# A change to a kernel

A Trainium2 kernel in raw Bass. Each change is traced through the code before it is run; then its result is given, and at the end why.

## The inputs

The reference program's inputs, by name, type and shape:

~~~text
L0_attn_hidden_states: float32 [4, 512, 1024]
L0_attn_W_in: float32 [4096, 1024]
L0_attn_conv_w: float32 [2048, 4]
L0_attn_conv_b: float32 [2048]
L0_attn_Wx: float32 [96, 2048]
L0_attn_dt_ln_w: float32 [64]
L0_attn_b_ln_w: float32 [16]
L0_attn_c_ln_w: float32 [16]
L0_attn_Wdt: float32 [2048, 64]
L0_attn_dt_bias: float32 [2048]
L0_attn_A: float32 [2048, 16]
L0_attn_D_param: float32 [2048]
L0_attn_W_out: float32 [1024, 2048]
L0_ffn_W: float32 [1024, 1024]
L0_ffn_b: float32 [1024]
L0_ffn_A: float32 [64, 1024]
L0_ffn_B: float32 [1024, 64]
L0_ffn_gate_w: float32 [4, 1024]
L0_ffn_gate_b: float32 [4]
~~~

## The kernel

This version passes the check below. Parts that the changes do not touch are left out, as marked.

~~~python
from contextlib import ExitStack
import concourse.bass as bass
from concourse import mybir
F32 = mybir.dt.float32
F32R = mybir.dt.float32r
ALU = mybir.AluOpType
ACT = mybir.ActivationFunctionType
AX = mybir.AxisListType
P = 128
MIXER_EPS = 1e-6
LN_EPS = 1e-5
LORA_RANKS = (8, 16, 32, 64)
SOFTPLUS_CAP = 30.0
NSEQ, T, H, D, N, R = 4, 512, 1024, 2048, 16, 64
TT, HT, DT = T // P, H // P, D // P
GT = 4
NG = DT // GT
S = R + 2 * N
KC = 4
NR = len(LORA_RANKS)
WK = 4
IN_HEAD = range(DT)
def low_of(b, k):
    return ("x_low" if b else "x_first", (b, k))
UNITS = [(b, g, n) for b in range(NSEQ) for g in range(NG) for n in range(N)]
PER_SEQ = NG * N
BANKS, SCRATCH, RAW, SPLIT = 3, 4, 4, 4
DECAYS, TURNED, DRIVES = 3, 2, 3
ADDED = TT - 1
GATES_BEFORE = (4, 16, 8, 4)
TURN_FIRST, ADD_FIRST = 30, 4
ENGINES = ("PE", "DVE", "ACT", "POOL", "SP")
class Once:
    def __init__(self, engine):
        self.engine, self.reached = engine, {}
    def wait_ge(self, semaphore, value):
        if self.reached.get(id(semaphore), 0) < value:
            self.engine.wait_ge(semaphore, value)
            self.reached[id(semaphore)] = value
class Plan:
    DELAY = {"PE": 0.25, "DVE": 0.13, "ACT": 0.13, "POOL": 0.15, "SP": 2.0}
    def __init__(self):
        self.pieces, self.work = {}, {e: [] for e in ENGINES}
        self.count, self.total = {}, {}
        self.pools = {"bank": BANKS, "scratch": SCRATCH, "raw": RAW, "split": SPLIT}
        self.place, self.before, self.prior = {}, {}, {}
        self.weights = []
    def put(self, engine, due, us, stage, key, needs=(), take=(), give=(), spare=0, kb=0):
        assert (stage, key) not in self.pieces, (stage, key)
        self.pieces[stage, key] = dict(engine=engine, due=due, us=us, name=(stage, key), needs=list(needs), take=list(take),
                                       give=list(give), spare=spare, kb=kb, order=len(self.pieces))
    def arrange(self):
        def e_of(name):
            return self.pieces[name]["engine"]
# ... lines 55 to 116 left out
def make_plan():
    plan = Plan()
    put = plan.put
    uses = {}
    def raw_weight(what, due, last, kb=256):
        n = uses[what] = uses.get(what, 0) + 1
        w = (what, n)
        plan.weights.append(dict(kind="raw", what=what, free=last, key=w))
        put("SP", due, 0.35, "raw_load", ("raw", w), take=[("raw", w)], kb=kb)
        return w
# ... lines 127 to 139 left out
    def split_product(stage, key, tile, due, needs, scratch):
        source, s = (lambda k: ("x1_low", (key[0], k))) if stage == "f_mm" else (lambda k: low_of(key[0], k)), key[0]
        for k in range(HT):
            if k % WK == 0:
                w, there = split_weight((tile, k // WK), due + k * 0.3, (stage, (*key, k + WK - 1)))
            put("PE", due + k * 0.3, 0.69, stage, (*key, k), [there, source(k), *(needs if k == 0 else [(stage, (*key, k - 1))])],
                take=[("bank", (stage, key))] if k == 0 else scratch if k == HT - 1 else [],
                give=[("split", w)] if k % WK == WK - 1 else [], spare=1 if k == 0 else 0)
    def products(b):
        return [(stage, (b, j, HT - 1)) for stage in ("u_mm", "g_mm") for j in range(DT)]
    def u_job(b, j, due):
        key = (b, j)
        split_product("u_mm", key, j, due, [], [("scratch", ("u", key))])
        put("ACT", due + 3, 0.69, "u_tap", key, [("u_mm", (b, j, HT - 1)), ("taps", 0)])
        put("DVE", due + 3.5, 2.18, "u_conv", key, [("u_tap", key)])
        put("ACT", due + 4, 0.53, "u_tanh", key, [("u_conv", key)])
        put("DVE", due + 4.5, 0.585, "u_silu", key, [("u_tanh", key)] + ([("o_mm", (b - 2, h, DT - 1)) for h in range(HT)] if b > 1 else []),
            give=[("bank", ("u_mm", key)), ("scratch", ("u", key))])
        return 8 * 0.69
    def g_job(b, j, due):
        key = (b, j)
        split_product("g_mm", key, DT + j, due, [], [("scratch", ("g", key))])
        put("ACT", due + 3, 0.5, "g_tanh", key, [("g_mm", (b, j, HT - 1))])
        put("DVE", due + 3.5, 0.57, "g_silu", key, [("g_tanh", key)], give=[("bank", ("g_mm", key))])
        put("SP", due + 4, 0.35, "g_store", key, [("g_silu", key)], give=[("scratch", ("g", key))], kb=256)
        return 8 * 0.69
    def ssm_job(b, due):
        whole = [("u_silu", (b, j)) for j in range(DT)]
        ws = [raw_weight(("w_x", i), due - 6, ("ssm_mm", (b, TT - 1)), 192) for i in range(DT // WK)]
        for tt in range(TT):
            put("PE", due + tt * 0.1, 3.6, "ssm_mm", (b, tt), whole + [("raw_load", ("raw", w)) for w in ws] if tt == 0 else
                [("ssm_mm", (b, tt - 1))], take=[("bank", ("ssm_mm", b))] if tt == 0 else [],
                give=[("raw", w) for w in ws] if tt == TT - 1 else [])
        put("ACT", due + 0.4, 0.5, "ssm_copy", b, [("ssm_mm", (b, TT - 1))] + ([("ssm_turn_b", b - 1)] if b else []) + (
            [("route_mask", b - 2)] if b > 1 else []), give=[("bank", ("ssm_mm", b))])
        put("DVE", due + 0.5, 3.0, "ssm_stat", b, [("ssm_copy", b)] + ([("ssm_turn_dt", b - 1)] if b else []) + (
            [("route_turn", b - 2)] if b > 1 else []))
        put("ACT", due + 0.6, 2.8, "ssm_sqrt", b, [("ssm_stat", b)])
        put("DVE", due + 0.7, 4.5, "ssm_norm", b, [("ssm_sqrt", b)])
        put("PE", due + 0.8, 0.45, "ssm_turn_dt", b, [("ssm_norm", b)], take=[("bank", ("ssm_turn_dt", b))])
        put("PE", due + 0.8, 0.45, "ssm_turn_b", b, [("ssm_norm", b)],
            take=[("bank", ("ssm_turn_b", b)), ("scratch", ("b_cols", b))])
        put("ACT", due + 0.9, 0.67, "dt_cols", b, [("ssm_turn_dt", b)] + ([("delta_mm", (b - 1, NG - 1, t)) for t in range(GT)] if b else []),
            give=[("bank", ("ssm_turn_dt", b))])
        put("ACT", due + 1.0, 0.67, "b_cols", b, [("ssm_turn_b", b)], give=[("bank", ("ssm_turn_b", b))])
        put("SP", due + 1, 0.35, "b_store", b, [("b_cols", b)], give=[("scratch", ("b_cols", b))], kb=32)
        return TT * 3.6 + 1.0
    def delta_job(b, g, half, due):
        tiles, old = (2 * half, 2 * half + 1), []
        if (b, g) >= (0, 2):
            b0, g0 = (b, g - 2) if g >= 2 else (b - 1, g + 2)
            old = [("decay", (UNITS.index((b0, g0, N - 1)), t)) for t in tiles] + [("du", (b0, g0))]
        beside = [("scan", (UNITS.index((b, g - 1, 4 * half + 1)), 0))] if g else []
        for t in tiles:
            key = (b, g, t)
            put("PE", due, 1.0, "delta_mm", key, [("dt_cols", b), *old, *beside, *[("delta_mm", (b, g, t - 1))] * (t % 2)],
                take=[("bank", ("delta_mm", (b, g, x))) for x in tiles] if t % 2 == 0 else [])
            put("DVE", due + 0.6, 0.645, "d_min", key, [("delta_mm", key), *old])
        put("ACT", due + 0.9, 2.3, "d_exp", (b, g, half), [("d_min", (b, g, t)) for t in tiles])
        put("ACT", due + 0.9, 2.6, "d_ln", (b, g, half), [("d_exp", (b, g, half))])
        for t in tiles:
            put("DVE", due + 1.2, 0.655, "d_max", (b, g, t), [("d_ln", (b, g, half))], give=[("bank", ("delta_mm", (b, g, t)))])
    def y_job(b, g, t, due):
        key, last = (b, g, t), UNITS.index((b, g, N - 1))
        put("SP", due - 3, 0.35, "g_load", key, [("g_store", (b, g * GT + t)), ("drive", last)],
            take=[("scratch", ("y", key))], spare=1, kb=256)
        put("PE", due, 0.45, "y_turn", key, [("add", (last, tt)) for tt in range(ADDED)] + [("sum", last)],
            take=[("bank", ("y_turn", key))])
        put("DVE", due + 0.3, 0.655, "y_skip", key, [("y_turn", key), ("du", (b, g))], give=[("bank", ("y_turn", key))])
        put("POOL", due + 2, 1.23, "y_gate", key, [("g_load", key), ("y_skip", key)], give=[("scratch", ("y", key))])
    def turn_back(name, s, h, due, needs):
        key = (s, h)
        product = ("bank", (name + "_mm", key))
        put("ACT", due, 0.56, name + "_copy", key, needs, give=[product])
        put("PE", due + 1, 0.45, name + "_turn", key, [(name + "_copy", key)], take=[("bank", (name + "_turn", key))],
            give=[("scratch", (name, key))])
        put("DVE", due + 1.5, 0.585, name + "_add", key, [(name + "_turn", key), ("rows_load", s)] + (
            [("x1_turn", (s, i)) for i in range(HT)] if name == "f" else []), give=[("bank", (name + "_turn", key))])
        return 0.45
    def out_job(s, h, due):
        key = (s, h)
        for k in range(DT):
            last = ("o_mm", (s, h, k | (WK - 1)))
            if k % WK == 0:
                w = raw_weight(("w_out", h, k // WK), due + 0.4 * k - 4, last)
            put("PE", due + 0.4 * k, 0.86, "o_mm", (s, h, k), [("raw_load", ("raw", w))] + (
                [("o_mm", (s, h, k - 1))] if k else [("y_gate", (s, j // GT, j % GT)) for j in range(DT)]),
                take=[("bank", ("o_mm", key))] if k == 0 else [("scratch", ("o", key))] if k == DT - 1 else [],
                give=[("raw", w)] if k % WK == WK - 1 else [], spare=1 if k == 0 else 0)
        return DT * 0.86 + turn_back("o", s, h, due + 6.5, [("o_mm", (s, h, DT - 1))])
    def ffn_job(s, h, due):
        split_product("f_mm", (s, h), 2 * DT + h, due, [("route_mm", (s, TT - 1))], [])
        put("PE", due + 3, 0.53, "f_lora", (s, h), [("lora_cols", s), ("f_mm", (s, h, HT - 1))], take=[("scratch", ("f", (s, h)))])
        return 8 * 0.69 + 0.53 + turn_back("f", s, h, due + 3.5, [("f_lora", (s, h))])
    def norm(name, s, due):
        added = [("o_add" if name == "ln1" else "f_add", (s, h)) for h in range(HT)]
        for i in range(TT):
            put("DVE", due + 0.1 * i, 1.4, name + "_stats", (s, i), added)
        put("DVE", due + 0.5, 0.3, name + "_var", s, [(name + "_stats", (s, i)) for i in range(TT)] + (
            [("ln1_norm", (s, TT - 1))] if name == "ln2" else [("ln2_norm", (s - 1, TT - 1))] if s else []))
        put("ACT", due + 0.6, 2.8, name + "_sqrt", s, [(name + "_var", s)])
        put("DVE", due + 0.7, 0.5, name + "_shift", s, [(name + "_sqrt", s)])
        for i in range(TT):
            put("ACT", due + 0.8 + 0.1 * i, 1.1, name + "_norm", (s, i), [(name + "_shift", s)])
    def x1_job(s, h, due):
        key = (s, h)
        old = products(s + 1) if s + 1 < NSEQ else [("f_mm", (s - 1, i, HT - 1)) for i in range(HT)]
        put("PE", due, 0.45, "x1_turn", key, [("ln1_norm", (s, TT - 1)), *old], take=[("bank", ("x1_turn", key))])
        put("ACT", due + 0.3, 0.59, "x1_high", key, [("x1_turn", key), *old])
        put("DVE", due + 0.6, 0.585, "x1_low", key, [("x1_high", key)], give=[("bank", ("x1_turn", key))])
        return 0.45
    def route_job(s, due):
        ws = [raw_weight(("route", i), due - 5, ("route_mm", (s, TT - 1)), 136) for i in range(HT // WK)]
        for tt in range(TT):
# ... lines 254 to 268 left out
    def beside(b):
        s, jobs = b - 1, []
        if 0 <= b < NSEQ:
            first = max(GATES_BEFORE[b], 8)
            jobs += [(5.5, lambda due, j=j: g_job(b, j, due)) for j in range(GATES_BEFORE[b], first)]
        if s >= 0:
            jobs += [(14.2, lambda due, h=h: out_job(s, h, due)) for h in range(HT)]
        if 0 <= b < NSEQ:
            jobs += [(5.5, lambda due, j=j: g_job(b, j, due)) for j in range(first, DT)]
        if s >= 0:
            jobs += [(4.0, lambda due: norm("ln1", s, due))]
            jobs += [(0.9, lambda due, h=h: x1_job(s, h, due)) for h in range(HT)]
            jobs += [(16.5, lambda due: route_job(s, due))]
            jobs += [(6.5, lambda due, h=h: ffn_job(s, h, due)) for h in range(HT)]
            jobs += [(0.0, lambda due: norm("ln2", s, due + 6))]
        if b + 1 < NSEQ:
            if b >= 0:
                jobs += [(4.0, lambda due: load_x(b + 1, due))]
            gates = GATES_BEFORE[b + 1] if b >= 0 else 0
            for j in range(DT):
                jobs += [(5.5, lambda due, j=j: u_job(b + 1, j, due))]
                jobs += [(5.5, lambda due, i=i: g_job(b + 1, i, due)) for i in range(j * gates // DT, (j + 1) * gates // DT)]
            jobs += [(20.0, lambda due: ssm_job(b + 1, due))]
            jobs += [(2.0, lambda due, half=half: delta_job(b + 1, 0, half, due)) for half in range(2)]
            jobs += [(5.5, lambda due, j=j: g_job(b + 1, j, due)) for j in range(gates, GATES_BEFORE[b + 1])]
        total, at = sum(cost for cost, _ in jobs), 0.0
        start, steps = (-150, 140) if b < 0 else (4 * PER_SEQ * b, 4 * PER_SEQ - 60)
        for cost, job in jobs:
            job(start + steps * at / total)
            at += cost
    def load_x(b, due):
        old = [("f_mm", (b - 2, h, HT - 1)) for h in range(HT)] if b > 1 else products(0) if b else []
        for k in range(HT):
            put("SP", due - 4 + 0.1 * k, 0.35, "raw_load", ("x", (b, k)), take=[("raw", (b, k))], kb=256)
            put("ACT", due + 0.1 * k, 0.62, "x_high", (b, k), [("raw_load", ("x", (b, k))), *old])
            put("POOL" if b else "DVE", due + 0.1 * k, 1.28 if b else 0.69, *low_of(b, k), [("x_high", (b, k))], give=[("raw", (b, k))])
    load_x(0, -200)
    put("SP", -185, 1.5, "consts", 0)
    put("DVE", -180, 0.5, "taps", 0, [("consts", 0)])
    put("SP", -20, 0.35, "rows_load", 0, kb=2048)
    for b in range(-1, NSEQ + 1):
        beside(b)
    for s in range(NSEQ):
        due = 4 * PER_SEQ * (s + 2) - 40
        put("SP", due, 0.35, "rows_store", s, [("ln2_norm", (s, TT - 1))], kb=2048)
        if s + 1 < NSEQ:
            put("SP", due + 1, 0.35, "rows_load", s + 1, [("rows_store", s)], kb=2048)
    for s, (b, g, n) in enumerate(UNITS):
        q = 4 * s
        put("SP", q - 10, 0.35, "fetch", s, [("b_store", b)] + ([("drive", s - 2)] if s > 1 else []), kb=256)
        if n == 0:
            put("POOL", q - 8.5, 4.95, "du", (b, g), [("d_max", (b, g, t)) for t in range(GT)] +
                [("u_silu", (b, g * GT + t)) for t in range(GT)] + ([("drive", s - 1)] if s else []))
# ... lines 322 to 332 left out
        for tt in range(TT):
# ... lines 334 to 344 left out
def build_mixer_ffn(nc, ins, out):
    x_rows, x_cols = ins["x_rows"], ins["x_cols"]
    plan = make_plan()
    place, before, count = plan.place, plan.before, plan.count
    with ExitStack() as ctx:
        def sbuf(name, shape, dtype=F32):
            return ctx.enter_context(nc.sbuf_tensor(name, shape, dtype))
        def psum(name, shape):
            return ctx.enter_context(nc.psum_tensor(name, shape, F32))
        def sem(name):
            return ctx.enter_context(nc.semaphore(name))
        b_rows_dram = nc.dram_tensor("b_rows", [NSEQ, N, T], F32, kind="Internal").ap()
        split_dram = nc.dram_tensor("w_split", [2 * DT + HT, HT // WK, P, 2, WK * P], F32, kind="Internal").ap()
        gates_dram = nc.dram_tensor("gates", [NSEQ, DT, P, T], F32, kind="Internal").ap()
        rows = sbuf("rows", [P, TT, H])
        cols_high = sbuf("cols_high", [P, HT, T], F32R)
        cols_low = sbuf("cols_low", [P, HT, T], F32R)
        raw = [sbuf(f"w_raw{i}", [P, WK * P]) for i in range(RAW)]
        split = [sbuf(f"w_split{i}", [P, 2, WK * P], F32R) for i in range(SPLIT)]
        chan = [sbuf(f"channels{i}", [P, DT, T]) for i in range(2)]
# ... lines 365 to 369 left out
        scratch = [sbuf(f"scratch{i}", [P, T]) for i in range(SCRATCH)]
# ... lines 371 to 398 left out
        banks = [psum(f"bank{i}", [P, T]) for i in range(BANKS)]
        state_banks = [psum(f"state_t{i}", [P, GT * P]) for i in range(TURNED)]
        decay = [psum(f"decay{i}", [P, T]) for i in range(DECAYS)]
        DMAS = ("raw_load", "w_load", "w_store", "g_store", "g_load", "rows_load", "rows_store", "b_store", "fetch", "consts")
        signal = {stage: sem(f"{stage}_done") for stage in plan.total if stage not in DMAS}
        raw_loaded = [sem(f"raw_loaded{i}") for i in range(RAW)]
        split_loaded = [sem(f"split_loaded{i}") for i in range(SPLIT)]
        split_stored = [sem(f"split_stored{i}") for i in range(SPLIT)]
        gate_stored = [sem(f"gate_stored{i}") for i in range(SCRATCH)]
        gate_loaded = [sem(f"gate_loaded{i}") for i in range(SCRATCH)]
        b_loaded = [sem(f"b_loaded{i}") for i in range(2)]
        rows_loaded, b_stored, out_stored, const_loaded = (
            sem("rows_loaded"), sem("b_stored"), sem("out_stored"), sem("const_loaded"))
        identity_zeroed, identity_made = sem("identity_zeroed"), sem("identity_made")
        vector_chain = sem("vector_chain")
        landed, stores, raised = {}, {}, {}
        for _, stage, key in plan.work["SP"]:
            if stage == "consts":
                continue
# ... lines 418 to 424 left out
                to, by = gate_stored[place["scratch", ("g", key)]], 16
            elif stage == "g_load":
                to, by = gate_loaded[place["scratch", ("y", key)]], 16
            elif stage == "fetch":
                to, by = b_loaded[key % 2], 16
            else:
                to, by = {"rows_load": rows_loaded, "b_store": b_stored, "rows_store": out_stored}[stage], 16
            raised[id(to)] = raised.get(id(to), 0) + by
            landed[stage, key] = (to, raised[id(to)])
        def read(s, tt):
            return done("add", (s, tt)) if tt < ADDED else done("scale", s)
        def done(stage, key):
            return landed[stage, key] if (stage, key) in landed else (signal[stage], count[stage, key])
# ... lines 438 to 443 left out
        CONSTS = 16 * len(consts)
# ... lines 445 to 451 left out
        def k_tiles(slot, cols=P):
            return slot[:, 0:WK * cols].rearrange("p (k m) -> p k m", k=WK)
        block = ctx.enter_context(nc.Block())
        @block.sync
        def _(engine):
            e = Once(engine)
            def load_consts():
                for dst, src in consts:
                    engine.dma_start(dst, src).then_inc(const_loaded, 16)
            for _, stage, key in plan.work["SP"]:
                if stage == "consts":
                    load_consts()
                elif stage == "raw_load":
# ... lines 465 to 478 left out
                        engine.dma_start(k_tiles(slot), ins["w_out"][h][:, i * WK:(i + 1) * WK, :]).then_inc(arrived, 16)
# ... lines 480 to 482 left out
                    else:
                        i = what[0][1]
                        both = k_tiles(slot, R + NR)
                        engine.dma_start(both[:, :, 0:R], ins["lora_a"][:, i * WK:(i + 1) * WK, :]).then_inc(arrived, 16)
                        engine.dma_start(both[:, :, R:R + NR], ins["gate_w"][:, i * WK:(i + 1) * WK, :]).then_inc(arrived, 16)
                elif stage == "w_store":
                    pair = split[place["split", key]]
                    e.wait_ge(*done("w_low", key))
                    engine.dma_start(split_dram[key[0]], pair[:, :, :].bitcast(F32)).then_inc(split_stored[place["split", key]], 16)
                elif stage == "w_load":
                    pair = split[place["split", key]]
# ... lines 494 to 500 left out
                elif stage == "g_store":
                    i = place["scratch", ("g", key)]
                    e.wait_ge(*done("g_silu", key))
                    engine.dma_start(gates_dram[key], scratch[i][:, :]).then_inc(gate_stored[i], 16)
                elif stage == "g_load":
                    b, g, t = key
# ... lines 507 to 511 left out
                elif stage == "b_store":
                    i = place["scratch", ("b_cols", key)]
                    e.wait_ge(*done("b_cols", key))
                    engine.dma_start(b_rows_dram[key, :, :], scratch[i][0:N, :]).then_inc(b_stored, 16)
                elif stage == "fetch":
                    b, g, n = UNITS[key]
                    e.wait_ge(*done("b_store", b))
                    if key > 1:
                        e.wait_ge(*done("drive", key - 2))
                    engine.dma_start(b_bcast[key % 2][:, :], b_rows_dram[b, n, :].partition_broadcast(P)).then_inc(b_loaded[key % 2], 16)
                elif stage == "rows_load":
                    if key:
                        e.wait_ge(*done("rows_store", key - 1))
                    engine.dma_start(rows[:, :, :], x_rows[key].rearrange("(a p) h -> p a h", p=P)).then_inc(rows_loaded, 16)
                elif stage == "rows_store":
                    e.wait_ge(*done("ln2_norm", (key, TT - 1)))
                    engine.dma_start(out[key].rearrange("(a p) h -> p a h", p=P), rows[:, :, :]).then_inc(out_stored, 16)
            for semaphore in [out_stored, b_stored, *gate_stored, *split_stored]:
                if id(semaphore) in raised:
                    e.wait_ge(semaphore, raised[id(semaphore)])
        @block.tensor
        def _(engine):
            e = Once(engine)
            def bank_of(stage, key):
                if before["bank", (stage, key)] is not None:
                    e.wait_ge(*done(*before["bank", (stage, key)]))
                return banks[place["bank", (stage, key)]]
            def turned(bank, tiles):
                for i, tile in enumerate(tiles):
                    last = engine.transpose(bank[0:tile.shape[1], i * P:(i + 1) * P], tile, identity[:, :])
                return last
            e.wait_ge(identity_made, 1)
            for _, stage, key in plan.work["PE"]:
# ... lines 545 to 551 left out
                    turned(state_banks[i % TURNED], [states[:, t, tt * P:(tt + 1) * P] for t in range(GT)]).then_inc(signal["turn"])
                elif stage in ("u_mm", "g_mm", "f_mm"):
                    b, j, k = key
                    bank = banks[place["bank", (stage, (b, j))]]
                    if k == 0:
                        bank_of(stage, (b, j))
                    if k == 0 and stage == "f_mm":
                        e.wait_ge(*done("route_mm", (b, TT - 1)))
                    w = slot_of[stage, (b, j, k | (WK - 1))]
                    e.wait_ge(*done("w_low" if w[1] <= kept_at[w[0]] else "w_load", w))
                    high, low = (k_tiles(split[place["split", w]][:, i, :]) for i in range(2))
                    e.wait_ge(*(done("x1_low", (b, k)) if stage == "f_mm" else done(*low_of(b, k))))
                    first, last = k == 0, k == HT - 1 and stage != "f_mm"
                    engine.matmul(bank[:, :], high[:, k % WK, :], cols_high[:, k, :], start=first, stop=False)
                    engine.matmul(bank[:, :], high[:, k % WK, :], cols_low[:, k, :], start=False, stop=False)
                    engine.matmul(bank[:, :], low[:, k % WK, :], cols_high[:, k, :], start=False, stop=last).then_inc(signal[stage])
                elif stage == "f_lora":
                    h = key[1]
                    half, col = h // (HT // 2), h % (HT // 2) * P
                    bank = banks[place["bank", ("f_mm", key)]]
                    e.wait_ge(*done("lora_cols", key[0]))
                    engine.matmul(bank[:, :], lora_b[half * R:(half + 1) * R, col:col + P],
                                  lora_cols[half * R:(half + 1) * R, :], start=False, stop=True).then_inc(signal["f_lora"])
                elif stage == "o_mm":
                    s, h, k = key
                    bank = banks[place["bank", ("o_mm", (s, h))]]
                    if k == 0:
                        bank_of("o_mm", (s, h))
                        for j in range(DT):
                            e.wait_ge(*done("y_gate", (s, j // GT, j % GT)))
                    w = raw_of["o_mm", (s, h, k | (WK - 1))][0]
                    e.wait_ge(*done("raw_load", ("raw", w)))
                    tile = k_tiles(raw[place["raw", w]])
                    engine.matmul(bank[:, :], tile[:, k % WK, :], chan[s % 2][:, k, :], start=(k == 0),
                                  stop=(k == DT - 1)).then_inc(signal["o_mm"])
                elif stage in ("o_turn", "f_turn"):
                    name = stage[0]
                    bank = bank_of(stage, key)
                    e.wait_ge(*done(name + "_copy", key))
                    cols = scratch[place["scratch", (name, key)]]
                    turned(bank, [cols[:, tt * P:(tt + 1) * P] for tt in range(TT)]).then_inc(signal[stage])
                elif stage == "y_turn":
                    b, g, t = key
                    bank = bank_of(stage, key)
                    for tt in range(ADDED):
                        e.wait_ge(*done("add", (UNITS.index((b, g, N - 1)), tt)))
                    e.wait_ge(*done("sum", UNITS.index((b, g, N - 1))))
                    turned(bank, [y_acc[:, tt, t * P:(t + 1) * P] for tt in range(TT)]).then_inc(signal["y_turn"])
                elif stage == "delta_mm":
# ... lines 601 to 605 left out
                    engine.matmul(bank[:, :], wdt[half * R:(half + 1) * R, col:col + P],
                                  dt_cols[half * R:(half + 1) * R, :], start=True, stop=True).then_inc(signal["delta_mm"])
                elif stage == "ssm_mm":
                    b, tt = key
# ... lines 610 to 615 left out
                    for k in range(DT):
                        w = raw_of["ssm_mm", (b, TT - 1)][k // WK]
                        e.wait_ge(*done("raw_load", ("raw", w)))
                        m = engine.matmul(dst[:, tt, :], chan[b % 2][:, k, tt * P:(tt + 1) * P],
                                          k_tiles(raw[place["raw", w]], S)[:, k % WK, :], start=(k == 0), stop=(k == DT - 1))
# ... lines 621 to 634 left out
                elif stage == "route_mm":
                    s, tt = key
                    C = R + NR
# ... lines 638 to 648 left out
                                              k_tiles(raw[place["raw", w]], C)[:, k % WK, :],
# ... lines 650 to 658 left out
        def _(engine):
            e = Once(engine)
            linked = 0
            for _, stage, key in plan.work["DVE"]:
# ... lines 663 to 703 left out
                elif stage == "u_silu":
# ... lines 705 to 707 left out
                    if b > 1:
                        for h in range(HT):
                            e.wait_ge(*done("o_mm", (b - 2, h, DT - 1)))
                    engine.scalar_tensor_tensor(chan[b % 2][:, j, :], bank[:, :], 1.0, conv[:, :], ALU.add, ALU.mult).then_inc(signal["u_silu"])
                elif stage == "g_silu":
                    bank, gate = banks[place["bank", ("g_mm", key)]], scratch[place["scratch", ("g", key)]]
                    e.wait_ge(*done("g_tanh", key))
                    engine.scalar_tensor_tensor(gate[:, :], gate[:, :], 1.0, bank[:, :], ALU.add, ALU.mult).then_inc(signal["g_silu"])
                elif stage == "d_min":
# ... lines 717 to 719 left out
                    if (b, g) >= (0, 2):
                        b0, g0 = (b, g - 2) if g >= 2 else (b - 1, g + 2)
                        e.wait_ge(*done("decay", (UNITS.index((b0, g0, N - 1)), t)))
                        e.wait_ge(*done("du", (b0, g0)))
                    engine.tensor_scalar(delta[:, g % 2, t, :], bank[:, :], dt_bias[:, j:j + 1], SOFTPLUS_CAP,
# ... lines 725 to 732 left out
                    j = g * GT + t
                    u, bank = chan[b % 2][:, j, :], banks[place["bank", ("y_turn", key)]]
                    e.wait_ge(*done("y_turn", key))
                    e.wait_ge(*done("du", (b, g)))
                    engine.scalar_tensor_tensor(u, u, d_param[:, j:j + 1], bank[:, :], ALU.mult, ALU.add).then_inc(signal["y_skip"])
                elif stage in ("o_add", "f_add"):
                    s, h = key
                    dst = rows[:, :, h * P:(h + 1) * P]
                    e.wait_ge(*done("rows_load", s))
                    e.wait_ge(*done(stage[0] + "_turn", key))
                    if stage == "f_add":
                        for h2 in range(HT):
                            e.wait_ge(*done("x1_turn", (s, h2)))
                    bank = banks[place["bank", (stage[0] + "_turn", key)]]
                    engine.tensor_tensor(dst, bank[:, :].rearrange("p (a q) -> p a q", a=TT), dst, ALU.add).then_inc(signal[stage])
                elif stage in ("ln1_stats", "ln2_stats"):
                    s, tt = key
                    for h in range(HT):
                        e.wait_ge(*done("o_add" if stage == "ln1_stats" else "f_add", (s, h)))
                    for i in range(H // 512):
                        engine.bn_stats(ln_stats[:, tt, i, :], rows[:, tt, i * 512:(i + 1) * 512]).then_inc(vector_chain)
                        linked += 1
                    e.wait_ge(vector_chain, linked)
                    engine.bn_aggr(ln_mv[:, tt, :], ln_stats[:, tt, :, :]).then_inc(signal[stage])
                elif stage in ("ln1_var", "ln2_var"):
# ... lines 758 to 760 left out
                    elif key:
                        e.wait_ge(*done("ln2_norm", (key - 1, TT - 1)))
                    engine.tensor_scalar(ln_rstd[:, :], ln_mv[:, :, 1], LN_EPS, None, ALU.add).then_inc(signal[stage])
                elif stage in ("ln1_shift", "ln2_shift"):
# ... lines 765 to 773 left out
                    engine.tensor_tensor(cols_low[:, k, :], raw[place["raw", key]][:, :], cols_high[:, k, :].bitcast(F32),
                                         ALU.subtract).then_inc(signal["x_first"])
# ... lines 776 to 778 left out
                    engine.tensor_tensor(cols_low[:, h, :], banks[place["bank", ("x1_turn", key)]][:, :],
                                         cols_high[:, h, :].bitcast(F32), ALU.subtract).then_inc(signal["x1_low"])
# ... lines 781 to 868 left out
        def _(engine):
            e = Once(engine)
            def scratch_of(holder):
                prior = before["scratch", holder]
                if prior is not None:
                    e.wait_ge(*done(*prior))
                return scratch[place["scratch", holder]]
            def products_done(b):
                for j in range(DT):
                    e.wait_ge(*done("u_mm", (b, j, HT - 1)))
                    e.wait_ge(*done("g_mm", (b, j, HT - 1)))
            for _, stage, key in plan.work["ACT"]:
# ... lines 881 to 966 left out
                    b, g, half = key
                    e.wait_ge(*done("d_exp", key))
                    for t in (2 * half, 2 * half + 1):
                        m = engine.activation(delta[:, g % 2, t, :], delta[:, g % 2, t, :], ACT.Ln, bias=1.0)
                    m.then_inc(signal["d_ln"])
                elif stage in ("o_copy", "f_copy"):
                    s, h = key
                    cols = scratch_of((stage[0], key))
                    e.wait_ge(*(done("o_mm", (s, h, DT - 1)) if stage == "o_copy" else done("f_lora", key)))
                    bias = 0.0 if stage == "o_copy" else ffn_b[:, h:h + 1]
                    engine.activation(cols[:, :], banks[place["bank", (stage[0] + "_mm", key)]][:, :], ACT.Identity,
                                      bias=bias).then_inc(signal[stage])
                elif stage in ("ln1_norm", "ln2_norm"):
                    s, tt = key
                    e.wait_ge(*done(stage[:3] + "_shift", s))
# ... lines 982 to 986 left out
                elif stage == "x1_high":
                    s, h = key
                    e.wait_ge(*done("x1_turn", key))
                    if s + 1 < NSEQ:
                        products_done(s + 1)
                    else:
                        for h2 in range(HT):
                            e.wait_ge(*done("f_mm", (s - 1, h2, HT - 1)))
                    engine.activation(cols_high[:, h, :], banks[place["bank", ("x1_turn", key)]][:, :], ACT.Copy).then_inc(signal["x1_high"])
                elif stage == "route_copy":
                    C = R + NR
                    e.wait_ge(*done("route_mm", (key, TT - 1)))
                    e.wait_ge(*done("ssm_turn_b", min(key + 1, NSEQ - 1)))
                    if key == NSEQ - 1:
                        e.wait_ge(*done("route_mask", key - 1))
# ... lines 1002 to 1006 left out
                elif stage == "lora_cols":
                    e.wait_ge(*done("route_turn", key))
                    if key:
                        for h in range(HT):
                            e.wait_ge(*done("f_lora", (key - 1, h)))
                    engine.activation(lora_cols[:, :], banks[place["bank", ("route_turn", key)]][:, :], ACT.Copy).then_inc(signal["lora_cols"])
                else:
# ... lines 1014 to 1052 left out
                    engine.tensor_tensor(y, y, gate[:, :], ALU.mult).then_inc(signal["y_gate"])
# ... lines 1054 to 1056 left out
                    engine.tensor_tensor(pair[:, 1, :], raw[place["raw", key]][:, :], pair[:, 0, :].bitcast(F32),
                                         ALU.subtract).then_inc(signal["w_low"])
# ... lines 1059 to 1061 left out
                    engine.tensor_tensor(cols_low[:, k, :], raw[place["raw", key]][:, :], cols_high[:, k, :].bitcast(F32),
                                         ALU.subtract).then_inc(signal["x_low"])
                else:
                    raise AssertionError(stage)
def kernel(**inputs):
# ... lines 1067 to 1069 left out
    P = 128
# ... lines 1071 to 1073 left out
    D = g["L0_attn_W_out"].shape[1]
    R = g["L0_attn_dt_ln_w"].shape[0]
    def lhs_tiles(w):
        m, k = w.shape
        return w.reshape(m // P, P, k // P, P).transpose(0, 3, 2, 1)
    def by_partition(v):
        return np.moveaxis(v.reshape(-1, P, *v.shape[1:]), 0, 1)
    def on_halves(w):
        return np.concatenate(np.split(w, 2, axis=1), axis=0)
# ... lines 1083 to 1086 left out
        "w_out": lhs_tiles(g["L0_attn_W_out"]),
# ... lines 1088 to 1106 left out
    ins = {k[3:]: nc.dram_tensor(k, v.shape, mybir.dt.from_np(v.dtype), kind="ExternalInput").ap()
           for k, v in arrays.items()}
    out = nc.dram_tensor("out", x.shape, F32, kind="ExternalOutput").ap()
# ... lines 1110 to 1113 left out
~~~

## The check

Each version is built for the chip and then run in the instruction-level simulator with its race detector on. The run must end, and the outputs must be finite and agree with the reference within bounds. A version can fail by a data race, a semaphore race, a deadlock, NaN or inf, wrong values, a read of memory that it has not written, or a refusal by the build. The simulator fills memory that was never written with NaN and refuses most reads of bytes that still belong to an earlier tile.

## Change 1, to the kernel above

~~~diff
--- before.py
+++ after.py
@@ -27,8 +27,9 @@
 BANKS, SCRATCH, RAW, SPLIT = 3, 4, 4, 4
 DECAYS, TURNED, DRIVES = 3, 2, 3
 ADDED = TT - 1
-GATES_BEFORE = (4, 16, 8, 4)
-TURN_FIRST, ADD_FIRST = 30, 4
+GATES_BEFORE = (4, 12, 12, 12)
+TURN_FIRST, ADD_FIRST = 60, 4
+OUT_PARTS = [(range(DT),)] * (NSEQ - 1) + [(range(2 * GT), range(2 * GT, 3 * GT), range(3 * GT, DT))]
 ENGINES = ("PE", "DVE", "ACT", "POOL", "SP")
 class Once:
     def __init__(self, engine):
@@ -207,32 +208,30 @@
             take=[("bank", ("y_turn", key))])
         put("DVE", due + 0.3, 0.655, "y_skip", key, [("y_turn", key), ("du", (b, g))], give=[("bank", ("y_turn", key))])
         put("POOL", due + 2, 1.23, "y_gate", key, [("g_load", key), ("y_skip", key)], give=[("scratch", ("y", key))])
-    def turn_back(name, s, h, due, needs):
-        key = (s, h)
-        product = ("bank", (name + "_mm", key))
-        put("ACT", due, 0.56, name + "_copy", key, needs, give=[product])
+    def turn_back(name, key, due, needs):
+        put("ACT", due, 0.56, name + "_copy", key, needs, give=[("bank", (name + "_mm", key))])
         put("PE", due + 1, 0.45, name + "_turn", key, [(name + "_copy", key)], take=[("bank", (name + "_turn", key))],
             give=[("scratch", (name, key))])
-        put("DVE", due + 1.5, 0.585, name + "_add", key, [(name + "_turn", key), ("rows_load", s)] + (
-            [("x1_turn", (s, i)) for i in range(HT)] if name == "f" else []), give=[("bank", (name + "_turn", key))])
-        return 0.45
-    def out_job(s, h, due):
-        key = (s, h)
-        for k in range(DT):
+        put("DVE", due + 1.5, 0.585, name + "_add", key, [(name + "_turn", key), ("rows_load", key[0])] + (
+            [("x1_turn", (key[0], i)) for i in range(HT)] if name == "f" else []), give=[("bank", (name + "_turn", key))])
+    def out_job(s, h, part, due):
+        key, tiles = (s, h, part), OUT_PARTS[s][part]
+        for k in tiles:
             last = ("o_mm", (s, h, k | (WK - 1)))
             if k % WK == 0:
-                w = raw_weight(("w_out", h, k // WK), due + 0.4 * k - 4, last)
-            put("PE", due + 0.4 * k, 0.86, "o_mm", (s, h, k), [("raw_load", ("raw", w))] + (
-                [("o_mm", (s, h, k - 1))] if k else [("y_gate", (s, j // GT, j % GT)) for j in range(DT)]),
-                take=[("bank", ("o_mm", key))] if k == 0 else [("scratch", ("o", key))] if k == DT - 1 else [],
-                give=[("raw", w)] if k % WK == WK - 1 else [], spare=1 if k == 0 else 0)
-        return DT * 0.86 + turn_back("o", s, h, due + 6.5, [("o_mm", (s, h, DT - 1))])
+                w = raw_weight(("w_out", h, k // WK), due + 0.4 * (k - tiles[0]) - 4, last)
+            put("PE", due + 0.4 * (k - tiles[0]), 0.86, "o_mm", (s, h, k), [("raw_load", ("raw", w))] + (
+                [("o_mm", (s, h, k - 1))] if k > tiles[0] else [("y_gate", (s, j // GT, j % GT)) for j in tiles]),
+                take=[("bank", ("o_mm", key))] if k == tiles[0] else [("scratch", ("o", key))] if k == tiles[-1] else [],
+                give=[("raw", w)] if k % WK == WK - 1 else [], spare=1 if k == tiles[0] else 0)
+        turn_back("o", key, due + 0.4 * len(tiles), [("o_mm", (s, h, tiles[-1]))])
     def ffn_job(s, h, due):
-        split_product("f_mm", (s, h), 2 * DT + h, due, [("route_mm", (s, TT - 1))], [])
+        split_product("f_mm", (s, h), 2 * DT + h, due, [], [])
         put("PE", due + 3, 0.53, "f_lora", (s, h), [("lora_cols", s), ("f_mm", (s, h, HT - 1))], take=[("scratch", ("f", (s, h)))])
-        return 8 * 0.69 + 0.53 + turn_back("f", s, h, due + 3.5, [("f_lora", (s, h))])
+        turn_back("f", (s, h), due + 3.5, [("f_lora", (s, h))])
     def norm(name, s, due):
-        added = [("o_add" if name == "ln1" else "f_add", (s, h)) for h in range(HT)]
+        added = [("o_add", (s, h, part)) for h in range(HT) for part in range(len(OUT_PARTS[s]))] if name == "ln1" else [
+            ("f_add", (s, h)) for h in range(HT)]
         for i in range(TT):
             put("DVE", due + 0.1 * i, 1.4, name + "_stats", (s, i), added)
         put("DVE", due + 0.5, 0.3, name + "_var", s, [(name + "_stats", (s, i)) for i in range(TT)] + (
@@ -272,7 +271,8 @@
             first = max(GATES_BEFORE[b], 8)
             jobs += [(5.5, lambda due, j=j: g_job(b, j, due)) for j in range(GATES_BEFORE[b], first)]
         if s >= 0:
-            jobs += [(14.2, lambda due, h=h: out_job(s, h, due)) for h in range(HT)]
+            last = len(OUT_PARTS[s]) - 1
+            jobs += [(0.45 + 0.86 * len(OUT_PARTS[s][last]), lambda due, h=h: out_job(s, h, last, due)) for h in range(HT)]
         if 0 <= b < NSEQ:
             jobs += [(5.5, lambda due, j=j: g_job(b, j, due)) for j in range(first, DT)]
         if s >= 0:
@@ -291,8 +291,11 @@
             jobs += [(20.0, lambda due: ssm_job(b + 1, due))]
             jobs += [(2.0, lambda due, half=half: delta_job(b + 1, 0, half, due)) for half in range(2)]
             jobs += [(5.5, lambda due, j=j: g_job(b + 1, j, due)) for j in range(gates, GATES_BEFORE[b + 1])]
+        if 0 <= b < NSEQ and len(OUT_PARTS[b]) > 1:
+            jobs += [(0.45 + 0.86 * len(tiles), lambda due, h=h, part=part: out_job(b, h, part, due))
+                     for part, tiles in enumerate(OUT_PARTS[b][:-1]) for h in range(HT)]
         total, at = sum(cost for cost, _ in jobs), 0.0
-        start, steps = (-150, 140) if b < 0 else (4 * PER_SEQ * b, 4 * PER_SEQ - 60)
+        start, steps = (-150, 140) if b < 0 else (4 * PER_SEQ * b, 4 * PER_SEQ - 36)
         for cost, job in jobs:
             job(start + steps * at / total)
             at += cost
@@ -310,9 +313,10 @@
         beside(b)
     for s in range(NSEQ):
         due = 4 * PER_SEQ * (s + 2) - 40
-        put("SP", due, 0.35, "rows_store", s, [("ln2_norm", (s, TT - 1))], kb=2048)
+        for tt in range(TT):
+            put("SP", due, 0.35, "rows_store", (s, tt), [("ln2_norm", (s, tt))], kb=512)
         if s + 1 < NSEQ:
-            put("SP", due + 1, 0.35, "rows_load", s + 1, [("rows_store", s)], kb=2048)
+            put("SP", due + 1, 0.35, "rows_load", s + 1, [("rows_store", (s, tt)) for tt in range(TT)], kb=2048)
     for s, (b, g, n) in enumerate(UNITS):
         q = 4 * s
         put("SP", q - 10, 0.35, "fetch", s, [("b_store", b)] + ([("drive", s - 2)] if s > 1 else []), kb=256)
@@ -407,8 +411,8 @@
         gate_stored = [sem(f"gate_stored{i}") for i in range(SCRATCH)]
         gate_loaded = [sem(f"gate_loaded{i}") for i in range(SCRATCH)]
         b_loaded = [sem(f"b_loaded{i}") for i in range(2)]
-        rows_loaded, b_stored, out_stored, const_loaded = (
-            sem("rows_loaded"), sem("b_stored"), sem("out_stored"), sem("const_loaded"))
+        out_stored = [sem(f"out_stored{i}") for i in range(TT)]
+        rows_loaded, b_stored, const_loaded = sem("rows_loaded"), sem("b_stored"), sem("const_loaded")
         identity_zeroed, identity_made = sem("identity_zeroed"), sem("identity_made")
         vector_chain = sem("vector_chain")
         landed, stores, raised = {}, {}, {}
@@ -428,7 +432,7 @@
             elif stage == "fetch":
                 to, by = b_loaded[key % 2], 16
             else:
-                to, by = {"rows_load": rows_loaded, "b_store": b_stored, "rows_store": out_stored}[stage], 16
+                to, by = {"rows_load": rows_loaded, "b_store": b_stored}.get(stage) or out_stored[key[1]], 16
             raised[id(to)] = raised.get(id(to), 0) + by
             landed[stage, key] = (to, raised[id(to)])
         def read(s, tt):
@@ -521,12 +525,14 @@
                     engine.dma_start(b_bcast[key % 2][:, :], b_rows_dram[b, n, :].partition_broadcast(P)).then_inc(b_loaded[key % 2], 16)
                 elif stage == "rows_load":
                     if key:
-                        e.wait_ge(*done("rows_store", key - 1))
+                        for tt in range(TT):
+                            e.wait_ge(*done("rows_store", (key - 1, tt)))
                     engine.dma_start(rows[:, :, :], x_rows[key].rearrange("(a p) h -> p a h", p=P)).then_inc(rows_loaded, 16)
                 elif stage == "rows_store":
-                    e.wait_ge(*done("ln2_norm", (key, TT - 1)))
-                    engine.dma_start(out[key].rearrange("(a p) h -> p a h", p=P), rows[:, :, :]).then_inc(out_stored, 16)
-            for semaphore in [out_stored, b_stored, *gate_stored, *split_stored]:
+                    s, tt = key
+                    e.wait_ge(*done("ln2_norm", key))
+                    engine.dma_start(out[s, tt * P:(tt + 1) * P, :], rows[:, tt, :]).then_inc(out_stored[tt], 16)
+            for semaphore in [*out_stored, b_stored, *gate_stored, *split_stored]:
                 if id(semaphore) in raised:
                     e.wait_ge(semaphore, raised[id(semaphore)])
         @block.tensor
@@ -555,8 +561,6 @@
                     bank = banks[place["bank", (stage, (b, j))]]
                     if k == 0:
                         bank_of(stage, (b, j))
-                    if k == 0 and stage == "f_mm":
-                        e.wait_ge(*done("route_mm", (b, TT - 1)))
                     w = slot_of[stage, (b, j, k | (WK - 1))]
                     e.wait_ge(*done("w_low" if w[1] <= kept_at[w[0]] else "w_load", w))
                     high, low = (k_tiles(split[place["split", w]][:, i, :]) for i in range(2))
@@ -574,16 +578,18 @@
                                   lora_cols[half * R:(half + 1) * R, :], start=False, stop=True).then_inc(signal["f_lora"])
                 elif stage == "o_mm":
                     s, h, k = key
-                    bank = banks[place["bank", ("o_mm", (s, h))]]
-                    if k == 0:
-                        bank_of("o_mm", (s, h))
-                        for j in range(DT):
+                    part = [k in tiles for tiles in OUT_PARTS[s]].index(True)
+                    tiles = OUT_PARTS[s][part]
+                    bank = banks[place["bank", ("o_mm", (s, h, part))]]
+                    if k == tiles[0]:
+                        bank_of("o_mm", (s, h, part))
+                        for j in tiles:
                             e.wait_ge(*done("y_gate", (s, j // GT, j % GT)))
                     w = raw_of["o_mm", (s, h, k | (WK - 1))][0]
                     e.wait_ge(*done("raw_load", ("raw", w)))
                     tile = k_tiles(raw[place["raw", w]])
-                    engine.matmul(bank[:, :], tile[:, k % WK, :], chan[s % 2][:, k, :], start=(k == 0),
-                                  stop=(k == DT - 1)).then_inc(signal["o_mm"])
+                    engine.matmul(bank[:, :], tile[:, k % WK, :], chan[s % 2][:, k, :], start=(k == tiles[0]),
+                                  stop=(k == tiles[-1])).then_inc(signal["o_mm"])
                 elif stage in ("o_turn", "f_turn"):
                     name = stage[0]
                     bank = bank_of(stage, key)
@@ -736,7 +742,7 @@
                     e.wait_ge(*done("du", (b, g)))
                     engine.scalar_tensor_tensor(u, u, d_param[:, j:j + 1], bank[:, :], ALU.mult, ALU.add).then_inc(signal["y_skip"])
                 elif stage in ("o_add", "f_add"):
-                    s, h = key
+                    s, h = key[:2]
                     dst = rows[:, :, h * P:(h + 1) * P]
                     e.wait_ge(*done("rows_load", s))
                     e.wait_ge(*done(stage[0] + "_turn", key))
@@ -748,7 +754,10 @@
                 elif stage in ("ln1_stats", "ln2_stats"):
                     s, tt = key
                     for h in range(HT):
-                        e.wait_ge(*done("o_add" if stage == "ln1_stats" else "f_add", (s, h)))
+                        if stage == "ln2_stats":
+                            e.wait_ge(*done("f_add", (s, h)))
+                        for part in range(len(OUT_PARTS[s]) if stage == "ln1_stats" else 0):
+                            e.wait_ge(*done("o_add", (s, h, part)))
                     for i in range(H // 512):
                         engine.bn_stats(ln_stats[:, tt, i, :], rows[:, tt, i * 512:(i + 1) * 512]).then_inc(vector_chain)
                         linked += 1
@@ -970,9 +979,9 @@
                         m = engine.activation(delta[:, g % 2, t, :], delta[:, g % 2, t, :], ACT.Ln, bias=1.0)
                     m.then_inc(signal["d_ln"])
                 elif stage in ("o_copy", "f_copy"):
-                    s, h = key
+                    s, h = key[:2]
                     cols = scratch_of((stage[0], key))
-                    e.wait_ge(*(done("o_mm", (s, h, DT - 1)) if stage == "o_copy" else done("f_lora", key)))
+                    e.wait_ge(*(done("o_mm", (s, h, OUT_PARTS[s][key[2]][-1])) if stage == "o_copy" else done("f_lora", key)))
                     bias = 0.0 if stage == "o_copy" else ffn_b[:, h:h + 1]
                     engine.activation(cols[:, :], banks[place["bank", (stage[0] + "_mm", key)]][:, :], ACT.Identity,
                                       bias=bias).then_inc(signal[stage])
~~~

### Trace

1. Hunks in order.
   - Constants: `GATES_BEFORE` becomes (4,12,12,12), `TURN_FIRST` 60, and new `OUT_PARTS`: one part for s=0..2, three parts (k 0–7, 8–11, 12–15) for s=3.
   - `turn_back` and `out_job`: keys become (s,h,part); scratch ("o",key), bank ("o_mm",key).
   - `ffn_job`: its need on `route_mm` is dropped.
   - `norm`: `added` lists all parts.
   - `beside`: the last part goes in b=s+1, earlier parts at the end of b=3; steps become `4 * PER_SEQ - 36`.
   - `rows_store`: four stores per s, on four semaphores `out_stored[tt]`; `rows_load` needs all four.
   - PE: the f_mm wait on route_mm is removed; o_mm start/stop go by part.
   - DVE: `o_add` key, `ln1_stats` waits. ACT: `o_copy` wait.

2. Do the new gate counts create each gate once? For b=0, the piece made ahead is range(0,4), then `first` = max(4,8) = 8 gives 4..7, then 8..15. For b=1..3, `range(j * gates // DT, (j + 1) * gates // DT)` with gates=12 gives 0:0..0 (empty), j=1: 0..0 (one), up to j=15: 11; the tail range(12,12) is empty. Then beside(b) has range(12,12) and range(12,16). Each of the 16 occurs once. Group 3 tiles 12..15 still precede x1 of s=b-1, whose needs list `products(s + 1)`.

3. Do names match across the new key? `out_job` for s=3, part 1: tiles 8..11; bank taken at k=8, scratch at k=11, raw given at k=11 (11 % 4 = 3). PE looks up `[k in tiles for tiles in OUT_PARTS[s]].index(True)`; k=8 gives 1, so the bank key is (3,h,1). Start is true at 8, stop at 11. `raw_of["o_mm", (s,h,k|3)]` uses an unchanged key. `o_copy` waits on `OUT_PARTS[s][key[2]][-1]`: 7, 11, 15; for f_copy the conditional never evaluates key[2]. For s=0 the part is range(16), as before. `last` in `beside` is captured late but not reassigned in the printed lines, and the jobs run inside the same call. The names agree.

4. Are partial products accumulated safely? Each part has its own bank from k=tiles[0] with start true, which the Trainium skill (PSUM page) says clears the bits over the bank before overwriting. `u_silu` waits on o_mm (b-2,h,DT-1), with b-2 at most 1, hence one-part sequences: complete.

5. Does an early part read chan before it is final? At k=0, PE waits `for j in tiles: done("y_gate", (s, j // GT, j % GT))`, j=0..7, groups 0 and 1; at k=8 group 2; at k=12 group 3. The matmul reads `chan[s % 2][:, k, :]` only for its own k. The y_skip and y_gate of later groups write other j. No shared bytes.

6. Three `o_add`s now read and write the same `rows[:, :, h*P:(h+1)*P]` on DVE. Nothing in the o_add branch waits on the earlier part, and the Trainium skill (Vector engine page) states that program order does not make a same-engine read-after-write safe. Is there an order by another route? o_add(3,0,1) waits on o_turn(3,0,1). Each o_turn takes a bank released by its own o_add, and `bank_of` on PE waits on the previous releaser. Between part 0 and part 1 of one h lie seven other heads, each taking two banks out of three; the bank that o_add(3,0,0) released must be retaken, either before o_turn(3,0,1) or by it, unless it lies idle through them all. Even then the other banks pass through later o_adds (3,1..7,0), whose counts on the same signal exceed that of (3,0,0). So PE has seen o_add(3,0,0) complete before it issues o_turn(3,0,1), and DVE waits on that. Part 1 h=7 against part 0 h=7 has the seven part-1 heads 0..6 in between; part 2 likewise. The exact order depends on `arrange`, which is left out; in due order the chain exists.

7. Is `rows` for s=3 loaded? o_add(3,·,0) waits rows_load 3, which waits the four stores of s=2, each after its ln2_norm. The o_adds for s=3 cannot touch rows of s=2.

8. Could that become a deadlock? o_turn(3,h,0) holds a bank until o_add, hence until rows_load 3, hence until f_add of all s=2 heads, which need f_turn banks. Three o_turns holding all banks before the last f_turn would lock. In beside(3) the parts come after ffn and ln2 in the job list, so their dues are later, and o_mm starts with spare=1. Slots are placed by the build-time planner, in `arrange`, left out; the printed dues point the safe way but do not prove it.

9. Removed f_mm wait on route_mm. f_mm only reads cols and its x1_low wait remains. What leaned on the wait: cols are rewritten by `x_high` and `x1_high`, which wait f_mm of all heads and nothing of route_mm. Route_mm's operand lines are left out, so assume it reads cols. Eight f_mm heads share three banks; by pigeonhole some head reuses a bank released by f_copy of another head. f_copy waits f_lora, f_lora waits `lora_cols`, that waits route_turn, which stands after route_mm through route_copy. So all f_mm done implies route_mm done. Can f_mm starve route of banks? spare=1 keeps one bank from f_mm starts, and route_mm then route_turn use one at a time.

10. Split stores. `e.wait_ge(*done("ln2_norm", key))` covers rows[:, tt, :]; `out[s, tt*P:(tt+1)*P, :]` equals row a*P+p of the old rearrange. Semaphore: out_stored[tt] is raised 16, 32, 48, 64 over s; store s+1 follows ln2_norm of s+1, behind rows_load s+1, which waited all four stores of s. So two increments are never in flight on one semaphore, the hazard which the Trainium skill (DMA page) describes. `.get(stage) or out_stored[key[1]]` reaches key[1] only for rows_store. The end loop waits all four. The ln2_norm body is partly left out; its loop per tt suggests one row block each.

11. `ln1_stats` waits every part for every h: for s=3, 24 o_adds; ln2_stats waits f_add alone. This also orders the same-engine read of rows on DVE.

12. Weighing. No fault follows from the printed lines. The riskiest new access is the second o_add onto the same rows with no direct wait; it is closed by `e.wait_ge(*done(*before["bank", (stage, key)]))` on PE, ahead of the o_turn that DVE awaits. The remaining doubt is a bank lock or a thin chain from the left-out planner. The forecast is a pass.

Verdict before the run: it passes the check (chance of passing: 75 in 100).

### Result

The version passed the check. It also gave the right result on a Trainium2 chip.

## Why change 1 passed

A near version failed with a semaphore race:

~~~text
SemaphoreRace: SP (I-937) waits for semaphore $193 out_stored >= 16, which can be met by SP (I-918) (incremented it to 16) and also by SP (I-924) (incremented it to 64): on hardware the wait may pass after either.
~~~

From that version to this one (the hunks that bear on the fault; 2 others are left out):

~~~diff
--- before.py
+++ after.py
@@ -411,6 +412,6 @@
         gate_loaded = [sem(f"gate_loaded{i}") for i in range(SCRATCH)]
         b_loaded = [sem(f"b_loaded{i}") for i in range(2)]
-        rows_loaded, b_stored, out_stored, const_loaded = (
-            sem("rows_loaded"), sem("b_stored"), sem("out_stored"), sem("const_loaded"))
+        out_stored = [sem(f"out_stored{i}") for i in range(TT)]
+        rows_loaded, b_stored, const_loaded = sem("rows_loaded"), sem("b_stored"), sem("const_loaded")
         identity_zeroed, identity_made = sem("identity_zeroed"), sem("identity_made")
         vector_chain = sem("vector_chain")
@@ -432,5 +433,5 @@
                 to, by = b_loaded[key % 2], 16
             else:
-                to, by = {"rows_load": rows_loaded, "b_store": b_stored, "rows_store": out_stored}[stage], 16
+                to, by = {"rows_load": rows_loaded, "b_store": b_stored}.get(stage) or out_stored[key[1]], 16
             raised[id(to)] = raised.get(id(to), 0) + by
             landed[stage, key] = (to, raised[id(to)])
@@ -531,6 +532,6 @@
                     s, tt = key
                     e.wait_ge(*done("ln2_norm", key))
-                    engine.dma_start(out[s, tt * P:(tt + 1) * P, :], rows[:, tt, :]).then_inc(out_stored, 16)
-            for semaphore in [out_stored, b_stored, *gate_stored, *split_stored]:
+                    engine.dma_start(out[s, tt * P:(tt + 1) * P, :], rows[:, tt, :]).then_inc(out_stored[tt], 16)
+            for semaphore in [*out_stored, b_stored, *gate_stored, *split_stored]:
                 if id(semaphore) in raised:
                     e.wait_ge(semaphore, raised[id(semaphore)])
~~~

The place that could most easily break is the output store, split from one DMA per sequence into four. In the near version all four raised a single semaphore: `.then_inc(out_stored, 16)`, so one sequence takes it through 16, 32, 48 and 64. The message says that SP's wait for `out_stored >= 16` can be met by I-918 (to 16) and also by I-924 (to 64). Likely the wait is the one before `rows_load` for `("rows_store", (0, 0))`, and the pair are stores of sequence 0; the message does not name stages.

The rule comes from the message, and the Trainium skill's DMA page agrees: two DMAs in flight on one semaphore can fill each other's count, so a value short of their full sum does not say which one landed.

This version gives each row block its own semaphore, `.then_inc(out_stored[tt], 16)`, chosen by `.get(stage) or out_stored[key[1]]`. The next increment of `out_stored[tt]` comes only after the following sequence's `rows_load`, which waits `done("rows_store", (key - 1, tt))` for every `tt`. One increment is in flight per semaphore, at 16, 32, 48, 64 over the four sequences. The kernel before the change was safe on one semaphore because it issued a single store per sequence and `rows_load` waited for it.

The trace in hindsight. The forecast was right. Step 10 decided it: counts of 16 to 64 per `out_stored[tt]`, with `rows_load` between sequences.

Step 9 is false in "`x_high` and `x1_high`, which wait f_mm of all heads": `x1_high` waits f_mm only when `s + 1 < NSEQ` fails; otherwise it calls `products_done(s + 1)`. `x_high` likewise lists f_mm only for `b > 1`; for b=1 it lists `products(0)`. The columns overwritten in those cases hold a sequence's x, not its x1, so the step's conclusion stands.

Step 8 is false as to ln2 in "so their dues are later": the job is `norm("ln2", s, due + 6)` at cost 0.0, so the first early part falls due before ln2. Its lock argument needs only the f_turns of s=2, which do fall due before the o_turns of the parts.

Steps 6, 8 and 9 rest on the left-out `arrange` (bank order, meaning of `spare`), and step 9 also on route_mm's left-out operands. The pass settles the bank-lock doubt and that the simulator found no race between `o_add` parts in the schedule built. The chip run settles only that its result was right there.

To carry over. When one DMA is split into several issued together, check that no two of them raise the same semaphore while a wait asks for an intermediate count, unless each increment that the wait does not count is ordered after the wait or after the increments that it counts; give each its own semaphore or order their increments.
